# A change to a kernel

A Trainium2 kernel in raw Bass. Each change is traced through the code before it is run; then its result is given, and at the end why.

## The inputs

From the reference program:

~~~python
kernel_name = 'mk_flamingo_gated_d1_seqx_r4_f23f47'
~~~

The reference program's inputs, by name, type and shape:

~~~text
x: float32 [32, 112, 256]
ctx_1024: float32 [32, 375, 256]
g_xattn: float32 [1]
g_ffn: float32 [1]
L0_xattn_Wq: float32 [256, 256]
L0_xattn_bq: float32 [256]
L0_xattn_Wk: float32 [256, 256]
L0_xattn_bk: float32 [256]
L0_xattn_Wv: float32 [256, 256]
L0_xattn_bv: float32 [256]
L0_xattn_Wo: float32 [256, 256]
L0_xattn_bo: float32 [256]
L0_ffn_r1_w: float32 [128, 262]
L0_ffn_r1_b: float32 [128]
L0_ffn_r2_w: float32 [32, 128]
L0_ffn_w_up: float32 [32, 1024, 256]
L0_ffn_w_down: float32 [32, 256, 512]
L0_ffn_a_up: float32 [16, 256, 256]
L0_ffn_a_down: float32 [16, 256, 128]
~~~

## The kernel

This version passes the check below. Parts that the changes do not touch are left out, as marked.

~~~python
from contextlib import ExitStack
import numpy as np
import concourse.bass as bass
from concourse import mybir
F32 = mybir.dt.float32
BF16 = mybir.dt.bfloat16
I32 = mybir.dt.int32
ALU = mybir.AluOpType
ACT = mybir.ActivationFunctionType
X = mybir.AxisListType.X
NB, T, C = 32, 112, 256
NH, DH = 16, 16
WINDOW = 128
assert T <= WINDOW
GB = 4
NG = NB // GB
NT = GB * T
HU = 4
NU = NH // HU
GU = GB * NU
VE = DH + 1
NE, NGRP, INTER, AINTER = 32, 16, 512, 128
HID = 128
NST = 6
TOKENS = NB * T
CAP = int(1.25 * TOKENS / NE)
HC = CAP // 2
ROW = C + NE + 1
BIG = float(1 << 20)
NCH, CHB = 4, NB // 4
DIGITS, DBITS, ROUNDS, CANDS = 3, 10, 5, 3
ABOVE = float(2 << DBITS)
KE = INTER // 128
KD = KE + 1
WE_COLS = 2 * 2 * INTER + KE * C
WA_COLS = 2 * 2 * AINTER + C
SCALE = 0.05
TAB = {}
# ... lines 39 to 41 left out
    TAB[_name] = slice(_at, _at + _n)
    _at += _n
TAB_COLS = _at
def table():
# ... lines 46 to 54 left out
    t[:T, TAB["causal"]] = np.where(q[None, :] > q[:, None], -1e30, 0.0)
    t[:T, TAB["lower"]] = q[:, None] < q[None, :]
    t[:, TAB["rev"]] = NE - np.arange(NE)
    t[:, TAB["slot0"]] = CAP * np.arange(NE) + BIG
    t[:, TAB["parity"]] = (row[:, None] // DH) % 2 == np.arange(2)[None, :]
    t[:, TAB["chunk"]] = (row[:, None] % NE) == (row[None, :] % NE)
    return t
def search_table():
    cols = 1 + CANDS
    sign = np.array([1, 1, 1, -1], np.float32)
    steps = [4 ** (ROUNDS - 1 - r) for r in range(ROUNDS)] + [0]
    above = [sign * np.array([0] + [j * s - 0.5 for j in range(1, cols)]) for s in steps]
    t = np.zeros((128, (2 * ROUNDS + 3) * cols), np.float32)
    for r in range(ROUNDS):
        t[:, r * 2 * cols:(r * 2 + 1) * cols] = sign * steps[r]
        t[:, (r * 2 + 1) * cols:(r * 2 + 2) * cols] = above[r + 1]
    t[:, -3 * cols:-2 * cols] = sign + above[0]
    t[:, -2 * cols:-cols] = sign
    t[:, -cols:] = [0, CAP, CAP, 2 * CAP - TOKENS]
    return t
def wait(eng, sem, value):
    if not (isinstance(value, int) and value <= 0):
        eng.wait_ge(sem, value)
class Plain:
    def __init__(self, sem):
        self.sem = sem
    def __call__(self, eng):
        eng.sem_inc(self.sem, 1)
class Chain:
    def __init__(self, eng, sem):
        self.eng, self.sem, self.base, self.n = eng, sem, 0, 0
    def __call__(self, ins, then=None):
        self.n += 1
        ins.then_inc(self.sem, 1)
        self.eng.wait_ge(self.sem, self.base + self.n)
        if then:
            then(self.eng)
    def enter(self, trip, per_trip):
        self.outer = self.base + self.n
        self.base, self.n, self.per_trip = self.outer + trip * per_trip, 0, per_trip
    def leave(self, trips):
        assert self.n == self.per_trip, (self.sem, self.n, self.per_trip)
        self.base, self.n = self.outer + trips * self.per_trip, 0
FRONT = [(0, "K", 0), (2, "K", 1), (3, "V", 0), (5, "X", 0), (6, "X", 1), (7, "Q", 0), (8, "Q", 1), (13, "V", 1)]
OUT = sorted([(NU * b + 8, "A", b) for b in range(GB)] + [(NU * b + 9, "O", b) for b in range(GB)])
ROUTE = [(GU + 10, "T", 0), (GU + 11, "T", 1), (GU + 14, "S", 0), (GU + 15, "H", 0)]
KINDS = (FRONT, OUT, ROUTE)
FIRST = (0, 0, 1)
STEPS = GU
TURN, WEIGH, ATT = 2, 3, 3
ROTATE = (1, 5, 8, 10)
LN1_STATS, LN1_APPLY = 0, 3
LN2_APPLY, XF_STATS = 7, {9: ("mean",), 11: ("zeros0",), 12: ("zeros1",), 13: ("min", "max")}
def at_step(s, lag, front, own, prev):
    found = []
    for kind, items in enumerate(KINDS):
        for n, (when, what, j) in enumerate(items):
            when += lag
            if kind == 0:
                assert when < STEPS
                hit, back = front and when == s, -1
            else:
                hit, back = (own and when == s, 0) if when < STEPS else (prev and when - STEPS == s, 1)
            if hit:
                found.append((kind, back, what, j, n))
    return found
def unit_at(s, lag, own, prev):
    u = s - lag
    return [(0, u)] if u >= 0 and own and u < GU else [(1, u + GU)] if u < 0 and prev else []
BS, BT, BO, BM = (0, 1), (2, 3), 4, (5, 6, 7)
POOL_LINKS, DVE_LINKS = 22, 34
def signal(eng, ins, sem, value):
    ins.then_inc(sem, 1)
    eng.wait_ge(sem, value)
def build(nc, d):
    ctx = ExitStack()
    with ctx:
        program(nc, d, ctx)
def program(nc, d, ctx):
    def sb(name, shape, dt=F32):
        return ctx.enter_context(nc.sbuf_tensor(name, shape, dt))
    def sem(name):
        return ctx.enter_context(nc.semaphore(name))
    tab = sb("tab", [128, TAB_COLS])
    ident = tab[:, TAB["ident"]]
    xf_all = sb("xf_all", [T, NB, ROW])
    hpre = sb("hpre", [HID, TOKENS])
    we = [[sb(f"we{s}{j}", [128, WE_COLS]) for j in range(2)] for s in range(2)]
# ... lines 143 to 145 left out
    banks = [ctx.enter_context(nc.psum_tensor(f"bank{i}", [128, 512], F32)) for i in range(8)]
    ARENA = 25440
    arena = sb("arena", [128, ARENA])
    used = [0]
    def take(parts, shape, dt=F32):
        n = int(np.prod(shape))
        words = n if dt in (F32, I32) else (n + 1) // 2
        a = arena[:, used[0]:used[0] + words]
        used[0] += words
        assert used[0] <= ARENA, used[0]
        a = a if dt == F32 else a.bitcast(dt)
        names = "abcd"[:len(shape)]
        if len(shape) > 1:
            a = a.rearrange(f"p ({' '.join(names)}) -> p {' '.join(names)}", **dict(zip(names, shape)))
        return a[0:parts]
# ... lines 161 to 170 left out
    rs1, rs2, tmp4 = (take(T, [GB]) for _ in range(3))
    bns = take(T, [GB, 6])
    xn = take(T, [GB, C])
    xnt = take(128, [2, NT])
    proj = [take(128, [NT]) for _ in range(2)]
    prot = [take(128, [NT]) for _ in range(2)]
    qt = [take(128, [2, NT]) for _ in range(2)]
    kt = [take(128, [2, NT]) for _ in range(2)]
    kz = [take(128, [2, 8, T]) for _ in range(2)]
    vx = [take(T, [GB, NH, VE]) for _ in range(2)]
    nmx = [take(T, [HU]) for _ in range(2)]
    pr = [take(T, [HU, T]) for _ in range(2)]
    prt = [take(T, [HU, T]) for _ in range(2)]
    rden = take(T, [NH])
    att = take(T, [C])
    attt = take(128, [2, T])
    x1 = [take(T, [GB, C]) for _ in range(2)]
    xf = take(T, [GB, C])
    st = take(T, [GB, NST])
    xft = we[1][0][:, 0:2 * NT].rearrange("p (c t) -> p c t", c=2)
    stt = we[1][0][0:NST, 2 * NT:3 * NT]
    pcos = [we[1][1][:, i * NT:(i + 1) * NT] for i in range(2)]
    spj = [we[1][0][0:T, 3 * NT + i * C:3 * NT + (i + 1) * C] for i in range(2)]
    used[0] = 0
    prb, w0, w1, h1, h2 = (take(T, [NB, NE]) for _ in range(5))
    sc = take(T, [CHB, NCH, NE])
    sc_flat = sc.rearrange("p j c e -> p (j c e)")
    sc_turned = sc.rearrange("p j c e -> p c j e")
    col = [take(T, [NB]) for _ in range(8)]
    se = take(128, [CHB * T])
    F16 = mybir.dt.float16
    part_bits = [take(128, [CHB * T], I32) for _ in range(DIGITS)]
    part = [take(128, [CHB * T], F16) for _ in range(DIGITS)]
    live = [part[0]] + [take(128, [CHB * T], F16) for _ in range(DIGITS - 1)]
    over = take(128, [CHB * T], F16)
    junk = [take(128, [CHB * T], F16) for _ in range(CANDS)]
    srt = take(128, [(2 * ROUNDS + 3) * (1 + CANDS)])
    cand, base, passed = take(128, [1 + CANDS]), take(128, [1 + CANDS]), take(128, [1])
    reached = take(128, [CANDS])
    cnt = take(128, [CANDS])
    found, found_i = take(128, [DIGITS]), take(128, [DIGITS], I32)
    vb = take(128, [1])
    thd, thr, cgt = take(NE, [NE]), take(T, [NE]), take(T, [NE])
    ge = take(T, [2, NB, NE], BF16)
    inc = [take(T, [2, NB + 1, NE], BF16) for _ in range(2)]
    lowb, onesb = take(T, [T], BF16), take(T, [T], BF16)
    ones = take(128, [T])
    dest = take(T, [2, NB], I32)
    used[0] = 0
    xr = [take(HC, [2, ROW]) for _ in range(4)]
    xet = [take(128, [2, CAP]) for _ in range(2)]
    th = [take(128, [CAP]) for _ in range(2)]
    gs = [take(128, [CAP]) for _ in range(2)]
    hh = [take(128, [KD, CAP]) for _ in range(2)]
    yt = [take(128, [2, CAP]) for _ in range(2)]
    yr = [take(HC, [2, C]) for _ in range(2)]
    fill = hpre[0:HC, 0:2 * ROW].rearrange("p (s c) -> p s c", s=2)
    zero = hpre[0:HC, 2 * ROW:2 * ROW + 2 * C].rearrange("p (s c) -> p s c", s=2)
    s_tab, s_first, s_const = sem("tables_in"), sem("first_weights_in"), sem("weights_in")
    s_filled, s_gl = sem("filling_made"), sem("gates_in")
    s_fo = sem("filling_out")
    s_setup, s_gate = sem("vector_setup"), sem("gates_ready")
    s_xin = sem("x_in")
    s_ctx = [sem("ctx_in0"), sem("ctx_in1")]
    s_mv1, s_rs1, s_xn, s_xnt = sem("mean1"), sem("rstd1"), sem("xn_ready"), sem("xnt_ready")
    s_xb = sem("bias_added")
    s_m = [sem("front_written"), sem("out_written"), sem("route_written")]
    s_mf = [sem("front_read"), sem("out_read"), sem("route_read")]
    s_proj, s_rot, s_rope, s_kz, s_v = (sem(n) for n in ("proj_ready", "rotated", "roped", "kz_ready", "v_ready"))
# ... lines 240 to 247 left out
    s_dve, s_act, s_pool = sem("vector_chain"), sem("scalar_chain"), sem("pool_chain")
# ... lines 249 to 252 left out
    GV = {}
# ... lines 254 to 263 left out
    def attention_done(eng):
        for s, v in GV.items():
            eng.wait_ge(s, v)
    def groups(eng_fori, body, chain=None, per_trip=0):
        body(-1, 1, True, False, False)
        body(0, 0, True, True, False)
        with eng_fori(0, (NG - 2) // 2) as i:
            if chain:
                chain.enter(i, per_trip)
            body(2 * i + 1, 1, True, True, True, i + 2)
            body(2 * i + 2, 0, True, True, True, i + 2)
            if chain:
                chain.leave((NG - 2) // 2)
        body(NG - 1, 1, False, True, True)
        body(NG, 0, False, False, True)
    w_sem = [sem("experts_in0"), sem("experts_in1")]
    s_pair = sem("pair_done")
    s_xs, s_xr = sem("rows_dispatched"), [sem(f"xr_in{i}") for i in range(4)]
    s_added = sem("rows_added")
    def load_pair(p, slot):
        for j in range(2):
            nc.sync.dma_start(we[slot][j][:], d["w_experts"][2 * p + j]).then_inc(w_sem[slot], 16)
        nc.sync.dma_start(wa[slot][:], d["w_adapters"][p]).then_inc(w_sem[slot], 16)
    s_h, s_lg, s_sub, s_e = sem("gelu_ready"), sem("logits_ready"), sem("logits_shifted"), sem("exp_of_logits")
    s_dig, s_ones, s_scr, s_set = sem("digits_in"), sem("ones_ready"), sem("scores_by_token"), sem("scores_turned")
    s_cnt, s_tot, s_thd, s_thr = sem("chunk_counts"), sem("totals"), sem("thresholds"), sem("thresholds_spread")
    s_ge, s_inc, s_slot, s_dest = sem("compared"), sem("prefix_ready"), sem("slots_counted"), sem("destinations")
    s_cand = sem("candidates")
    def routing_scalar(act):
# ... lines 293 to 295 left out
        act.wait_ge(s_sub, 1)
        nc.scalar.activation(w0, w0, ACT.Exp).then_inc(s_e, 1)
        act.wait_ge(s_set, 1)
        nc.scalar.copy(se[:, 0:GB * T], banks[2][:, 0:GB * T])
        nc.scalar.copy(se[:, GB * T:], banks[3][:, 0:GB * T]).then_inc(s_set, 1)
        for k in range(DIGITS):
            with nc.scalar.Fori(0, ROUNDS) as r:
                act.wait_ge(s_cand, (ROUNDS + 1) * k + r + 1)
                nc.scalar.activation(junk[2], live[k], ACT.Sign, bias=cand[:, 3:4],
                                     accum_out=cnt[:, 2:3]).then_inc(s_cnt, 1)
    def routing_tensor(pe):
        attention_done(pe)
        for b in range(NB):
            pe.wait_ge(s_h, b // GB + 1)
            last = nc.tensor.matmul(banks[b // 16][0:T, (b % 16) * NE:(b % 16 + 1) * NE],
                                    hpre[:, b * T:(b + 1) * T], r2t[:], start=True, stop=True)
        last.then_inc(s_lg, 1)
        pe.wait_ge(s_scr, 1)
        for j in range(CHB):
            last = nc.tensor.transpose(banks[2 + j // GB][:, (j % GB) * T:(j % GB + 1) * T],
                                       sc_flat[:, j * 128:(j + 1) * 128], ident[0:T, 0:T])
        last.then_inc(s_set, 1)
        with nc.tensor.Fori(0, DIGITS * ROUNDS) as r:
            pe.wait_ge(s_cnt, 2 * r + 2)
            nc.tensor.matmul(banks[4][:, 0:CANDS], tab[:, TAB["chunk"]], cnt, start=True, stop=True).then_inc(s_tot, 1)
        pe.wait_ge(s_thd, 1)
        nc.tensor.matmul(banks[5][0:T, 0:NE], ones[0:NE], thd, start=True, stop=True).then_inc(s_thr, 1)
        pe.wait_ge(s_ge, 1)
        pe.wait_ge(s_inc, 1)
        for w in range(2):
            for q in range(2):
                out = banks[2 * w + q][0:T, :]
                nc.tensor.matmul(out, lowb, ge[:, w, q * 16:(q + 1) * 16, :], start=True, stop=False)
                nc.tensor.matmul(out, onesb, inc[1][:, w, q * 16:(q + 1) * 16, :], start=False, stop=True)
        nc.tensor.matmul(banks[6][0:T, 0:NE], onesb, inc[1][:, 0, NB, :], start=True, stop=True).then_inc(s_slot, 1)
    def routing_vector(dve, link):
        attention_done(dve)
        over_b = lambda a: a.unsqueeze(1).to_broadcast([T, NB, NE])
        over_e = lambda a: a.unsqueeze(2).to_broadcast([T, a.shape[1], NE])
        rev = over_b(tab[0:T, TAB["rev"]])
        nc.vector.memset(ones, 1.0).then_inc(s_ones, 1)
        nc.vector.memset(onesb, 1.0).then_inc(s_ones, 1)
        nc.vector.tensor_copy(lowb, tab[0:T, TAB["lower"]]).then_inc(s_ones, 1)
        for i in range(2):
            link(nc.vector.memset(inc[i][:, :, 0, :], 0.0))
        dve.wait_ge(s_lg, 1)
        for q in range(2):
            lg = banks[q][0:T, :].rearrange("p (b e) -> p b e", e=NE)
            link(nc.vector.tensor_reduce(col[0][:, q * 16:(q + 1) * 16], lg, X, ALU.max))
            link(nc.vector.tensor_tensor(w0[:, q * 16:(q + 1) * 16, :], lg, over_e(col[0][:, q * 16:(q + 1) * 16]),
                                         ALU.subtract))
        dve.sem_inc(s_sub, 1)
        dve.wait_ge(s_e, 1)
        link(nc.vector.tensor_reduce(col[1], w0, X, ALU.add))
        link(nc.vector.reciprocal(col[2], col[1]))
        link(nc.vector.tensor_tensor(prb, w0, over_e(col[2]), ALU.mult))
        def choose(values, top, hit):
            link(nc.vector.tensor_reduce(top, values, X, ALU.max))
            link(nc.vector.tensor_tensor(w1, values, over_e(top), ALU.is_equal))
            link(nc.vector.tensor_tensor(w1, w1, rev, ALU.mult))
            link(nc.vector.tensor_reduce(col[3], w1, X, ALU.max))
            link(nc.vector.tensor_tensor(hit, w1, over_e(col[3]), ALU.is_equal))
        choose(prb, col[4], h1)
        link(nc.vector.scalar_tensor_tensor(w0, h1, -2.0, prb, ALU.mult, ALU.add))
        choose(w0, col[5], h2)
        link(nc.vector.tensor_tensor(w1, h1, h2, ALU.add))
        link(nc.vector.tensor_tensor(w0, prb, w1, ALU.mult))
        link(nc.vector.tensor_copy(sc_turned, w0))
        dve.sem_inc(s_scr, 1)
        link(nc.vector.tensor_scalar(w1, w1, -1.0, None, ALU.add))
        dve.wait_ge(s_set, 1)
        link(nc.vector.tensor_tensor(sc_turned, w0, w1, ALU.add))
        link(nc.vector.tensor_tensor(col[6], col[4], col[5], ALU.add))
        link(nc.vector.reciprocal(col[7], col[6]))
        link(nc.vector.tensor_scalar(col[7], col[7], gates[0:T, 2:3], None, ALU.mult))
        link(nc.vector.tensor_tensor(col[4], col[4], col[7], ALU.mult))
        link(nc.vector.tensor_tensor(col[5], col[5], col[7], ALU.mult))
        link(nc.vector.tensor_tensor(w0, h1, over_e(col[4]), ALU.mult))
        link(nc.vector.tensor_tensor(w1, h2, over_e(col[5]), ALU.mult))
        link(nc.vector.tensor_tensor(xf_all[:, :, C:C + NE], w0, w1, ALU.add))
        dve.wait_ge(s_dig, 16)
        dve.wait_ge(s_set, 2)
        cols = 1 + CANDS
        for k in range(DIGITS):
            shift = DBITS * (DIGITS - 1 - k)
            last = nc.vector.tensor_scalar(part_bits[k], se.bitcast(I32), shift, (1 << DBITS) - 1,
                                           ALU.logical_shift_right, ALU.bitwise_and)
        link(last)
        for k in range(DIGITS):
            last = nc.vector.tensor_scalar(part[k], part_bits[k], 1.0, None, ALU.add)
        link(last)
        for k in range(DIGITS):
            if k:
                top = found[:, k - 1:k]
                nc.vector.tensor_scalar(over, live[k - 1], top, ABOVE, ALU.is_gt, ALU.mult)
                link(nc.vector.scalar_tensor_tensor(live[k], live[k - 1], top, part[k], ALU.is_equal, ALU.mult))
                link(nc.vector.tensor_tensor(live[k], live[k], over, ALU.add))
            link(nc.vector.tensor_copy(cand, srt[:, 2 * ROUNDS * cols:(2 * ROUNDS + 1) * cols]))
            dve.sem_inc(s_cand, 1)
            with nc.vector.Fori(0, ROUNDS) as r:
                link.enter(r, 4)
                for j in range(CANDS - 1):
                    last = nc.vector.tensor_scalar(junk[j], live[k], cand[:, 1 + j:2 + j], None, ALU.is_ge, ALU.add,
                                                   accum_out=cnt[:, j:j + 1])
                link(last)
                dve.sem_inc(s_cnt, 1)
                link(nc.vector.scalar_tensor_tensor(base, srt[:, (2 * ROUNDS + 1) * cols:(2 * ROUNDS + 2) * cols],
                                                    cand[:, 0:1], srt[:, bass.ds((2 * r + 1) * cols, cols)],
                                                    ALU.mult, ALU.add))
                dve.wait_ge(s_tot, ROUNDS * k + r + 1)
                link(nc.vector.scalar_tensor_tensor(reached, banks[4][:, 0:CANDS], 0.0,
                                                    srt[:, (2 * ROUNDS + 2) * cols + 1:(2 * ROUNDS + 3) * cols],
                                                    ALU.add, ALU.is_ge, accum_out=passed))
                link(nc.vector.scalar_tensor_tensor(cand, srt[:, bass.ds(2 * r * cols, cols)], passed, base,
                                                    ALU.mult, ALU.add))
                dve.sem_inc(s_cand, 1)
                link.leave(ROUNDS)
            link(nc.vector.tensor_copy(found[:, k:k + 1], cand[:, 0:1]))
        link(nc.vector.tensor_scalar(found_i, found, -1.0, None, ALU.add))
        for k in range(DIGITS - 1):
            last = nc.vector.tensor_scalar(found_i[:, k:k + 1], found_i[:, k:k + 1], DBITS * (DIGITS - 1 - k), None,
                                           ALU.logical_shift_left)
        link(last)
        link(nc.vector.tensor_tensor(vb.bitcast(I32), found_i[:, 0:1], found_i[:, 1:2], ALU.bitwise_or))
        link(nc.vector.tensor_tensor(vb.bitcast(I32), vb.bitcast(I32), found_i[:, 2:3], ALU.bitwise_or))
        link(nc.vector.tensor_scalar(thd, ident[0:NE, 0:NE], vb[0:NE, 0:1], None, ALU.mult))
        dve.sem_inc(s_thd, 1)
        dve.wait_ge(s_thr, 1)
        link(nc.vector.tensor_copy(thr, banks[5][0:T, 0:NE]))
        tb = thr.unsqueeze(1).unsqueeze(1).to_broadcast([T, NCH, CHB, NE])
        for w, op in ((0, ALU.is_gt), (1, ALU.is_equal)):
            for c in range(NCH):
                rows = slice(c * CHB, (c + 1) * CHB)
                link(nc.vector.tensor_tensor(ge[:, w, rows, :], sc[:, :, c, :],
                                             thr.unsqueeze(1).to_broadcast([T, CHB, NE]), op))
        dve.sem_inc(s_ge, 1)
        src, step = ge, 1
        for n in range(5):
            dst = inc[(n + 1) % 2]
            s_ = src[:, :, 1:, :] if n else ge
            link(nc.vector.tensor_copy(dst[:, :, 1:1 + step, :], s_[:, :, 0:step, :]))
            for w in range(2):
                link(nc.vector.tensor_tensor(dst[:, w, 1 + step:, :], s_[:, w, step:, :],
                                             s_[:, w, 0:NB - step, :], ALU.add))
            src, step = dst, 2 * step
        dve.sem_inc(s_inc, 1)
        dve.wait_ge(s_slot, 1)
        link(nc.vector.tensor_copy(cgt, banks[6][0:T, 0:NE]))
        for q in range(2):
            rows = slice(q * 16, (q + 1) * 16)
            pg = banks[q][0:T, :].rearrange("p (b e) -> p b e", e=NE)
            pq = banks[2 + q][0:T, :].rearrange("p (b e) -> p b e", e=NE)
            link(nc.vector.tensor_tensor(w0[:, rows, :], ge[:, 0, rows, :], pg, ALU.mult))
            link(nc.vector.tensor_tensor(w1[:, rows, :], cgt.unsqueeze(1).to_broadcast([T, 16, NE]), pq, ALU.add))
        link(nc.vector.tensor_tensor(w1, w1, ge[:, 1], ALU.mult))
        link(nc.vector.tensor_tensor(w0, w0, w1, ALU.add))
        link(nc.vector.tensor_tensor(w1, ge[:, 0], ge[:, 1], ALU.add))
        link(nc.vector.scalar_tensor_tensor(w1, w1, -BIG, w0, ALU.mult, ALU.add))
        link(nc.vector.tensor_scalar(w0, w0, float(CAP), BIG, ALU.is_ge, ALU.mult))
        link(nc.vector.tensor_tensor(w0, w0, w1, ALU.add))
        link(nc.vector.tensor_tensor(w0, w0, over_b(tab[0:T, TAB["slot0"]]), ALU.add))
        for k, hit in enumerate((h1, h2)):
            link(nc.vector.tensor_tensor(w1, w0, hit, ALU.mult))
            link(nc.vector.tensor_reduce(col[0], w1, X, ALU.add))
            link(nc.vector.tensor_copy(dest[:, k, :], col[0]))
        dve.sem_inc(s_dest, 1)
    s_xet, s_xrt, s_up, s_th, s_hh, s_yt, s_yts, s_yw, s_yr = (sem(n) for n in (
        "xet_ready", "rows_turned", "up_done", "tanh_ready", "hidden_ready", "down_done", "yt_ready",
        "y_turned", "y_ready"))
    s_gs = sem("gated")
    LAST = NE - 4
    def experts_sync(sp):
        def load_rows(e, slot):
            nc.sync.dma_start(xr[slot], d["slots"][e]).then_inc(s_xr[slot], 16)
        sp.wait_ge(s_xs, 16 * 2 * NB)
        for e in range(4):
            load_rows(e, e)
        with nc.sync.Fori(0, NE // 4 - 1) as i:
            for s in range(2):
                sp.wait_ge(s_pair, 2 * i + s + 1)
                load_pair(2 * i + s + 2, s)
                sp.wait_ge(s_added, 32 * (4 * i + 2 * s + 2))
                for j in range(2):
                    load_rows(4 * i + 4 + 2 * s + j, 2 * s + j)
    def experts_pool(pool, link):
        attention_done(pool)
        pool.wait_ge(s_dest, 1)
        pool.wait_ge(s_fo, 16 * (NE + 1))
        slots = d["slots_flat"]
        for b in range(NB):
            for k in range(2):
                nc.gpsimd.indirect_dma_start(slots, bass.IndirectOffsetOnAxis(ap=dest[:, k, b:b + 1], axis=0),
                                             xf_all[:, b, :], None, bounds_check=NE * CAP - 1,
                                             oob_is_err=False).then_inc(s_xs, 16)
        def expert(e, j):
            pool.wait_ge(s_yr, e + 1)
            wait(pool, s_added, 32 * e)
            plain(pool)
            for h in range(2):
                nc.gpsimd.indirect_dma_start(d["out"], bass.IndirectOffsetOnAxis(
                    ap=xr[j][:, h, ROW - 1:ROW].bitcast(I32), axis=0), yr[j % 2][:, h, :], None,
                    compute_op=ALU.add).then_inc(s_added, 16)
        for j in range(4):
            expert(j, j)
        with nc.gpsimd.Fori(1, NE // 4) as i:
            for j in range(4):
                expert(4 * i + j, j)
        pool.wait_ge(s_added, 32 * NE)
    def experts_scalar(act):
        def expert(e, j):
            act.wait_ge(s_xrt, e + 1)
            wait(act, s_up, KD * (e - 1))
            nc.scalar.copy(xet[j % 2].rearrange("p c t -> p (c t)"), banks[4][:, 0:2 * CAP]).then_inc(s_xet, 1)
            for k in range(KD):
                n, m = KD * e + k, KD * j + k
                act.wait_ge(s_up, n + 1)
                wait(act, s_gs, n - 1)
                nc.scalar.activation(th[m % 2], banks[m % 4][:, 0:CAP], ACT.Tanh, scale=0.5).then_inc(s_th, 1)
            act.wait_ge(s_yt, e + 1)
            wait(act, s_yw, e - 1)
            nc.scalar.copy(yt[j % 2][:, 0, :], banks[5][:, 0:CAP])
            nc.scalar.copy(yt[j % 2][:, 1, :], banks[6][:, 0:CAP]).then_inc(s_yts, 1)
        for j in range(4):
            expert(j, j)
        with nc.scalar.Fori(1, NE // 4) as i:
            for j in range(4):
                expert(4 * i + j, j)
    def experts_vector(dve, link):
        def turned(e, j):
            dve.wait_ge(s_yw, e + 1)
            wait(dve, s_added, 32 * (e - 1))
            for h in range(2):
                last = nc.vector.tensor_scalar(yr[j % 2][:, h, :], banks[7][0:HC, h * C:(h + 1) * C],
                                               xr[j][:, h, bass.ds(C + e, 1)], None, ALU.mult)
            last.then_inc(s_yr, 1)
        def expert(e, j):
            for k in range(KD):
                n, m = KD * e + k, KD * j + k
                dve.wait_ge(s_th, n + 1)
                signal(dve, nc.vector.scalar_tensor_tensor(gs[m % 2], th[m % 2], 1.0, banks[m % 4][:, 0:CAP],
                                                           ALU.add, ALU.mult), s_gs, n + 1)
                if k == 0:
                    wait(dve, s_yt, e - 1)
                if k < KE:
                    nc.vector.tensor_tensor(hh[j % 2][:, k, :], gs[m % 2], banks[m % 4][:, CAP:2 * CAP],
                                            ALU.mult).then_inc(s_hh, 1)
                else:
                    nc.vector.scalar_tensor_tensor(hh[j % 2][:, k, :], gs[m % 2], SCALE,
                                                   banks[m % 4][:, CAP:2 * CAP], ALU.mult,
                                                   ALU.mult).then_inc(s_hh, 1)
            turned(e, j)
        for j in range(4):
            expert(j, j)
        with nc.vector.Fori(1, NE // 4) as i:
            for j in range(4):
                expert(4 * i + j, j)
    def experts_tensor(pe):
        def turn_rows(e, j, loads):
            pe.wait_ge(s_xr[j], 16 * loads)
            wait(pe, s_xet, e)
            for c in range(2):
                for h in range(2):
                    last = nc.tensor.transpose(banks[4][:, c * CAP + h * HC:c * CAP + (h + 1) * HC],
                                               xr[j][:, h, c * 128:(c + 1) * 128], ident[0:HC, 0:HC])
            last.then_inc(s_xrt, 1)
        def up(e, j, k):
            n, m = KD * e + k, KD * j + k
            wait(pe, s_hh, n - 3)
            w, width, at = (we[j // 2][j % 2], INTER, k * 128) if k < KE else (wa[j // 2], AINTER, 0)
            for part in range(2):
                for c in range(2):
                    col0 = c * 2 * width + part * width + at
                    last = nc.tensor.matmul(banks[m % 4][:, part * CAP:(part + 1) * CAP], w[:, col0:col0 + 128],
                                            xet[j % 2][:, c, :], start=(c == 0), stop=(c == 1))
            last.then_inc(s_up, 1)
        def down(e, j, k):
            pe.wait_ge(s_hh, KD * e + k + 1)
            if k == 0:
                wait(pe, s_yts, e)
            w, col0 = (we[j // 2][j % 2], 4 * INTER + k * C) if k < KE else (wa[j // 2], 4 * AINTER)
            for o in range(2):
                last = nc.tensor.matmul(banks[5 + o][:, 0:CAP], w[:, col0 + o * 128:col0 + (o + 1) * 128],
                                        hh[j % 2][:, k, :], start=(k == 0), stop=(k == KD - 1))
            if k == KD - 1:
                last.then_inc(s_yt, 1)
        def turn_back(e, j):
            pe.wait_ge(s_yts, e + 1)
            wait(pe, s_yr, e)
            for h in range(2):
                for o in range(2):
                    last = nc.tensor.transpose(banks[7][0:HC, h * C + o * 128:h * C + (o + 1) * 128],
                                               yt[j % 2][:, o, h * HC:(h + 1) * HC], ident)
            last.then_inc(s_yw, 1)
        def four(i, loads, first, last_four):
            for j in range(4):
# ... lines 591 to 604 left out
                if j % 2 == 1:
                    pe.wait_ge(s_yt, e + 1)
                    pe.sem_inc(s_pair, 1)
                turn_back(e, j)
        turn_rows(0, 0, 1)
        four(0, 1, True, False)
        with nc.tensor.Fori(1, NE // 4 - 1) as i:
            four(i, i + 1, False, False)
        four(NE // 4 - 1, NE // 4, False, True)
    @block.sync
    def _(sp):
# ... lines 616 to 619 left out
        nc.sync.dma_start(xin, x_rows[:, 0:GB, :]).then_inc(s_xin, 16)
        nc.sync.dma_start(tab[:], d["table"]).then_inc(s_tab, 16)
        nc.sync.dma_start(gbo, d["bo"].partition_broadcast(T)).then_inc(s_first, 16)
        nc.sync.dma_start(bvb, d["bv"].partition_broadcast(T)).then_inc(s_const, 16)
        for dst, name in ((wv, "wv"), (wq, "wq"), (wo, "wo"), (r1t, "r1t"), (r1s, "r1s"), (r1b, "r1b"),
                          (r2t[:], "r2t")):
            nc.sync.dma_start(dst, d[name]).then_inc(s_const, 16)
        def fill_slots():
            sp.wait_ge(s_filled, 2)
            with nc.sync.Fori(0, NE) as e:
                nc.sync.dma_start(d["slots"][e], fill).then_inc(s_fo, 16)
            nc.sync.dma_start(d["out"][TOKENS:TOKENS + CAP, :].rearrange("(s p) c -> p s c", p=HC),
                              zero).then_inc(s_fo, 16)
        def group(g, par, front, own, prev, _=1):
            if front and own:
# ... lines 635 to 642 left out
                plain(sp)
                nc.sync.dma_start(xin, x_rows[:, bass.ds(GB * (g + 1), GB), :]).then_inc(s_xin, 16)
                if not prev:
                    fill_slots()
                    load_pair(0, 0)
            if prev:
                wait(sp, s_x1, GB * g)
                plain(sp)
                nc.sync.dma_start(o_rows[:, bass.ds(GB * (g - 1), GB), :], x1[1 - par]).then_inc(s_xout, 16)
            if prev:
                wait(sp, s_ln2a, g)
                plain(sp)
                nc.sync.dma_start(xf_all[:, bass.ds(GB * (g - 1), GB), 0:C], xf).then_inc(s_xfc, 16)
        sp.sem_inc(s_xfc, 1)
        groups(nc.sync.Fori, group)
        attention_done(sp)
        load_pair(1, 1)
        nc.sync.dma_start(srt, d["search"]).then_inc(s_dig, 16)
        experts_sync(sp)
    @block.gpsimd
    def _(pool):
        link = Chain(pool, s_pool)
# ... lines 665 to 671 left out
        def ln1_rstd(n):
            wait(pool, s_mv1, n + 1)
            plain(pool)
            link(nc.gpsimd.tensor_scalar(tmp4, mv1[:, :, 1], 1e-5, None, ALU.add))
            signal(pool, nc.gpsimd.tensor_tensor(rs1, tmp4, half_pow[:, 0:4], ALU.pow), s_rs1, n + 1)
        def add_bias(n, par):
            wait(pool, s_xin, 16 * (n + 1))
            pool.wait_ge(s_gate, 2)
            wait(pool, s_ln2a, n - 1)
            wait(pool, s_xout, 16 * (n - 1))
            signal(pool, nc.gpsimd.tensor_tensor(x1[par], xin, gbo.unsqueeze(1).to_broadcast([T, GB, C]),
                                                 ALU.add), s_xb, n + 1)
        def rope(n, par, z):
            wait(pool, s_rot, 4 * n + z + 1)
            link(nc.gpsimd.tensor_tensor(prot[z % 2].rearrange("p (b t) -> p b t", b=GB),
                                         prot[z % 2].rearrange("p (b t) -> p b t", b=GB),
                                         tab[:, TAB["sin"]].unsqueeze(1).to_broadcast([128, GB, T]), ALU.mult))
            if z < 2:
                wait(pool, s_kz, 4 * GB * (n - 1))
                dst = kt[par][:, z, :]
            else:
                wait(pool, s_s, GU * (n - 1))
                dst = qt[par][:, z - 2, :]
            signal(pool, nc.gpsimd.tensor_tensor(dst, pcos[z % 2], prot[z % 2], ALU.add), s_rope, 4 * n + z + 1)
        def spread(n, par, b):
            if b == 0:
                wait(pool, s_rope, 4 * n + 2)
            wait(pool, s_s, GU * n + NU * (b - 1))
            for r in range(4):
                rows = slice(32 * r, 32 * r + 32)
                signal(pool, nc.gpsimd.tensor_tensor(
                    kz[b % 2][rows, :, 2 * r:2 * r + 2, :],
                    kt[par][rows, :, b * T:(b + 1) * T].unsqueeze(2).to_broadcast([32, 2, 2, T]),
                    tab[rows, TAB["parity"]].unsqueeze(1).unsqueeze(3).to_broadcast([32, 2, 2, T]),
                    ALU.mult), s_kz, 4 * (GB * n + b) + r + 1)
        def ln2_rstd(r):
            wait(pool, s_ln2, r + 1)
            plain(pool)
            link(nc.gpsimd.tensor_scalar(tmp4, mv2[:, :, 1], 1e-5, None, ALU.add))
            signal(pool, nc.gpsimd.tensor_tensor(rs2, tmp4, half_pow[:, 0:4], ALU.pow), s_rs2, r + 1)
        def router_stats(r):
            wait(pool, s_mean, r + 1)
            plain(pool)
            link(nc.gpsimd.tensor_scalar(tmp4, mv3[:, :, 1], float(C) / (C - 1), None, ALU.mult))
            link(nc.gpsimd.tensor_tensor(st[:, :, 1], tmp4, half_pow[:, 4:8], ALU.pow))
            link(nc.gpsimd.tensor_tensor(tmp4, mv3[:, :, 0], mv3[:, :, 0], ALU.mult))
            link(nc.gpsimd.tensor_tensor(tmp4, tmp4, mv3[:, :, 1], ALU.add), plain)
            link(nc.gpsimd.tensor_scalar(tmp4, tmp4, float(C), None, ALU.mult))
            signal(pool, nc.gpsimd.tensor_tensor(st[:, :, 4], tmp4, half_pow[:, 4:8], ALU.pow), s_st, r + 1)
        def group(g, par, front, own, prev, _=1):
# ... lines 722 to 752 left out
    def _(act):
# ... lines 754 to 756 left out
        def item(q, par, kind, what, j, n):
            src = banks[BM[kind]]
            wait(act, s_m[kind], len(KINDS[kind]) * q + n + 1)
            if what == "X":
                if j == 0:
                    wait(act, s_proj, 4 * q)
                nc.scalar.copy(xnt[:, :, 2 * j * T:2 * (j + 1) * T],
                               src[:, 0:4 * T].rearrange("p (c t) -> p c t", c=2)).then_inc(s_xnt, 1)
                act.wait_ge(s_xnt, 2 * q + j + 1)
                act.sem_inc(s_mf[kind], 1)
            elif what in "KQ":
                z = j + (2 if what == "Q" else 0)
                wait(act, s_rot, 4 * q + z - 1)
                nc.scalar.activation(proj[z % 2], src[:, 0:NT], ACT.Identity, bias=bqk[:, z:z + 1],
                                     scale=1.0 if z < 2 else DH ** -0.5).then_inc(s_proj, 1)
                act.wait_ge(s_proj, 4 * q + z + 1)
                act.sem_inc(s_mf[kind], 1)
            elif what == "T":
                nc.scalar.copy(xft[:, :, 2 * j * T:2 * (j + 1) * T],
                               src[:, 0:4 * T].rearrange("p (c t) -> p c t", c=2)).then_inc(s_xft, 1)
                act.wait_ge(s_xft, 3 * q + j + 1)
                act.sem_inc(s_mf[kind], 1)
            elif what == "S":
                nc.scalar.copy(stt, src[0:NST, 0:NT]).then_inc(s_xft, 1)
                act.wait_ge(s_xft, 3 * q + 3)
                act.sem_inc(s_mf[kind], 1)
            elif what == "A":
                wait(act, s_x1, GB * q + j)
                nc.scalar.copy(attt, src[:, 0:2 * T].rearrange("p (c t) -> p c t", c=2)).then_inc(s_attt, 1)
                act.wait_ge(s_attt, GB * q + j + 1)
                act.sem_inc(s_mf[kind], 1)
# ... lines 788 to 791 left out
        def group(g, par, front, own, prev, _=1):
# ... lines 793 to 813 left out
    def _(dve):
        link = Chain(dve, s_dve)
        for par in range(2):
            nc.vector.memset(vx[par], 1.0).then_inc(s_setup, 1)
        dve.wait_ge(s_tab, 16)
        nc.vector.tensor_copy(identb, tab[0:T, TAB["ident"]][:, 0:T]).then_inc(s_setup, 1)
        nc.vector.tensor_copy(causalb, tab[0:T, TAB["causal"]]).then_inc(s_setup, 1)
        dve.wait_ge(s_setup, 4)
        dve.wait_ge(s_gate, 1)
        dve.wait_ge(s_first, 16 * 3)
        nc.vector.tensor_scalar(gates[:, 2:3], gates[:, 1:2], 0.5, None, ALU.mult).then_inc(s_setup, 1)
        nc.vector.tensor_scalar(gbo, gbo, gates[0:T, 0:1], None, ALU.mult).then_inc(s_gate, 1)
        nc.vector.tensor_scalar(bqk[:, 2:4], bqk[:, 2:4], DH ** -0.5, None, ALU.mult).then_inc(s_gate, 1)
        def ln1_stats(n):
            wait(dve, s_xin, 16 * (n + 1))
            wait(dve, s_xn, n)
            for b in range(GB):
                last = nc.vector.bn_stats(bns[:, b, :], xin[:, b, :])
            link(last, plain)
            for b in range(GB):
                last = nc.vector.bn_aggr(mv1[:, b, :], bns[:, b, :])
            link(last)
            dve.sem_inc(s_mv1, 1)
        def ln1_apply(n):
            wait(dve, s_rs1, n + 1)
            wait(dve, s_xnt, 2 * n)
            for b in range(GB):
                last = nc.vector.tensor_scalar(xn[:, b, :], xin[:, b, :], mv1[:, b, 0:1], rs1[:, b:b + 1],
                                               ALU.subtract, ALU.mult)
            signal(dve, last, s_xn, n + 1)
        def rotate(n, z):
            wait(dve, s_proj, 4 * n + z + 1)
            wait(dve, s_rope, 4 * n + z - 1)
            plain(dve)
            nc.vector.stream_shuffle(prot[z % 2], proj[z % 2],
                                     mask=[i + DH // 2 if i % DH < DH // 2 else i - DH // 2 for i in range(32)])
            nc.vector.tensor_tensor(pcos[z % 2].rearrange("p (b t) -> p b t", b=GB),
                                    proj[z % 2].rearrange("p (b t) -> p b t", b=GB),
                                    tab[:, TAB["cos"]].unsqueeze(1).to_broadcast([128, GB, T]),
                                    ALU.mult).then_inc(s_rot, 1)
        def values(q, par, j, kind, n):
            wait(dve, s_m[kind], len(KINDS[kind]) * q + n + 1)
            wait(dve, s_pv, GU * (q - 1))
            nc.vector.tensor_tensor(
                vx[par][:, 2 * j:2 * j + 2, :, 0:DH],
                banks[BM[kind]][0:T, 0:2 * C].rearrange("p (b h d) -> p b h d", b=2, h=NH),
                bvb.rearrange("p (h d) -> p h d", h=NH).unsqueeze(1).to_broadcast([T, 2, NH, DH]),
                ALU.add).then_inc(s_v, 1)
            dve.wait_ge(s_v, 2 * q + j + 1)
            dve.sem_inc(s_mf[kind], 1)
# ... lines 864 to 878 left out
        def ln2_apply(r, par):
            wait(dve, s_rs2, r + 1)
            wait(dve, s_xfc, 1 + 16 * r)
            for b in range(GB):
                last = nc.vector.tensor_scalar(xf[:, b, :], x1[par][:, b, :], mv2[:, b, 0:1], rs2[:, b:b + 1],
                                               ALU.subtract, ALU.mult)
            signal(dve, last, s_ln2a, r + 1)
# ... lines 886 to 911 left out
        def group(g, par, front, own, prev, _=1):
            for s in range(STEPS):
# ... lines 914 to 921 left out
                if own:
                    wait(dve, s_s, GU * g + s + 1)
                    nc.vector.tensor_reduce(nmx[s % 2], banks[BS[s % 2]][0:T, 0:HU * T].rearrange(
                        "p (h k) -> p h k", h=HU), X, ALU.max, negate=True).then_inc(s_mx, 1)
                for back, u in unit_at(s, TURN, own, prev):
                    if u % 2 == 0:
# ... lines 928 to 950 left out
    def _(pe):
# ... lines 952 to 1001 left out
        def scores(g, par, s):
            b, k = s // NU, s % NU
            out = banks[BS[s % 2]][0:T, 0:HU * T]
            if s == 0:
                wait(pe, s_rope, 4 * (g + 1))
            if k == 0:
                wait(pe, s_kz, 4 * (GB * g + b + 1))
            nc.tensor.matmul(out, identb, causalb.unsqueeze(1).to_broadcast([T, HU, T]), start=True, stop=False)
            t, h = divmod(HU * k, 8)
            nc.tensor.matmul(out, qt[par][:, t, b * T:(b + 1) * T], kz[b % 2][:, t, h:h + HU, :],
                             start=False, stop=True).then_inc(s_s, 1)
        def turn(q, u):
            wait(pe, s_exp, GU * q + u + 1)
            wait(pe, s_pte[u % 2], GU // 2 * q + u // 2)
            for j in range(HU):
                last = nc.tensor.transpose(banks[BT[u % 2]][0:T, j * T:(j + 1) * T], pr[u % 2][:, j, :],
                                           ident[0:T, 0:T])
            last.then_inc(s_ptr, 1)
        def weigh(q, par, u):
            b, k = u // NU, u % NU
            if u == 0:
                wait(pe, s_v, 2 * (q + 1))
            if k == 0:
                wait(pe, s_att, GB * q + b)
            wait(pe, s_pte[u % 2], GU // 2 * q + u // 2 + 1)
            for j in range(HU):
                h = HU * k + j
                last = nc.tensor.matmul(banks[BO][0:T, h * VE:(h + 1) * VE], prt[u % 2][:, j, :],
                                        vx[par][:, b, h, :], start=True, stop=True)
            last.then_inc(s_pv, 1)
# ... lines 1032 to 1050 left out
def kernel(**inputs):
# ... lines 1052 to 1078 left out
    d = {n[:-3]: nc.dram_tensor(n, v.shape, mybir.dt.from_np(v.dtype), kind="ExternalInput").ap()
         for n, v in arrays.items()}
    d["out"] = nc.dram_tensor("rows_out", (TOKENS + CAP, C), F32, kind="ExternalOutput").ap()
    slots = nc.dram_tensor("slots", (NE * CAP, ROW), F32).ap()
# ... lines 1083 to 1088 left out
~~~

## The check

Each version is built for the chip and then run in the instruction-level simulator with its race detector on. The run must end, and the outputs must be finite and agree with the reference within bounds. A version can fail by a data race, a semaphore race, a deadlock, NaN or inf, wrong values, a read of memory that it has not written, or a refusal by the build. The simulator fills memory that was never written with NaN and refuses most reads of bytes that still belong to an earlier tile.

## Change 1, to the kernel above

~~~diff
--- before.py
+++ after.py
@@ -192,7 +192,7 @@
     pcos = [we[1][1][:, i * NT:(i + 1) * NT] for i in range(2)]
     spj = [we[1][0][0:T, 3 * NT + i * C:3 * NT + (i + 1) * C] for i in range(2)]
     used[0] = 0
-    prb, w0, w1, h1, h2 = (take(T, [NB, NE]) for _ in range(5))
+    prb, w0, w1, h1, h2, w2 = (take(T, [NB, NE]) for _ in range(6))
     sc = take(T, [CHB, NCH, NE])
     sc_flat = sc.rearrange("p j c e -> p (j c e)")
     sc_turned = sc.rearrange("p j c e -> p c j e")
@@ -211,8 +211,9 @@
     found, found_i = take(128, [DIGITS]), take(128, [DIGITS], I32)
     vb = take(128, [1])
     thd, thr, cgt = take(NE, [NE]), take(T, [NE]), take(T, [NE])
-    ge = take(T, [2, NB, NE], BF16)
-    inc = [take(T, [2, NB + 1, NE], BF16) for _ in range(2)]
+    ge = take(T, [2, NE, NB], BF16)
+    inc = take(T, [2, NE, NB], BF16)
+    fresh = take(T, [2, NE, NB], BF16)
     lowb, onesb = take(T, [T], BF16), take(T, [T], BF16)
     ones = take(128, [T])
     dest = take(T, [2, NB], I32)
@@ -320,14 +321,15 @@
             nc.tensor.matmul(banks[4][:, 0:CANDS], tab[:, TAB["chunk"]], cnt, start=True, stop=True).then_inc(s_tot, 1)
         pe.wait_ge(s_thd, 1)
         nc.tensor.matmul(banks[5][0:T, 0:NE], ones[0:NE], thd, start=True, stop=True).then_inc(s_thr, 1)
+        part_of = lambda a, w, q: a[:, w, :, q * 16:(q + 1) * 16].rearrange("p e b -> p b e")
         pe.wait_ge(s_ge, 1)
         pe.wait_ge(s_inc, 1)
         for w in range(2):
             for q in range(2):
                 out = banks[2 * w + q][0:T, :]
-                nc.tensor.matmul(out, lowb, ge[:, w, q * 16:(q + 1) * 16, :], start=True, stop=False)
-                nc.tensor.matmul(out, onesb, inc[1][:, w, q * 16:(q + 1) * 16, :], start=False, stop=True)
-        nc.tensor.matmul(banks[6][0:T, 0:NE], onesb, inc[1][:, 0, NB, :], start=True, stop=True).then_inc(s_slot, 1)
+                nc.tensor.matmul(out, lowb, part_of(ge, w, q), start=True, stop=False)
+                nc.tensor.matmul(out, onesb, part_of(inc, w, q), start=False, stop=True)
+        nc.tensor.matmul(banks[6][0:T, 0:NE], onesb, inc[:, 0, :, NB - 1], start=True, stop=True).then_inc(s_slot, 1)
     def routing_vector(dve, link):
         attention_done(dve)
         over_b = lambda a: a.unsqueeze(1).to_broadcast([T, NB, NE])
@@ -335,9 +337,9 @@
         rev = over_b(tab[0:T, TAB["rev"]])
         nc.vector.memset(ones, 1.0).then_inc(s_ones, 1)
         nc.vector.memset(onesb, 1.0).then_inc(s_ones, 1)
-        nc.vector.tensor_copy(lowb, tab[0:T, TAB["lower"]]).then_inc(s_ones, 1)
-        for i in range(2):
-            link(nc.vector.memset(inc[i][:, :, 0, :], 0.0))
+        nc.vector.tensor_scalar(lowb, tab[0:T, TAB["lower"]], -1.0, None, ALU.add).then_inc(s_ones, 1)
+        link(nc.vector.memset(fresh, 1.0))
+        link(nc.vector.memset(fresh[:, :, :, 0], 0.0))
         dve.wait_ge(s_lg, 1)
         for q in range(2):
             lg = banks[q][0:T, :].rearrange("p (b e) -> p b e", e=NE)
@@ -392,24 +394,22 @@
                 link(nc.vector.tensor_tensor(live[k], live[k], over, ALU.add))
             link(nc.vector.tensor_copy(cand, srt[:, 2 * ROUNDS * cols:(2 * ROUNDS + 1) * cols]))
             dve.sem_inc(s_cand, 1)
-            with nc.vector.Fori(0, ROUNDS) as r:
-                link.enter(r, 4)
+            for r in range(ROUNDS):
                 for j in range(CANDS - 1):
                     last = nc.vector.tensor_scalar(junk[j], live[k], cand[:, 1 + j:2 + j], None, ALU.is_ge, ALU.add,
                                                    accum_out=cnt[:, j:j + 1])
                 link(last)
                 dve.sem_inc(s_cnt, 1)
                 link(nc.vector.scalar_tensor_tensor(base, srt[:, (2 * ROUNDS + 1) * cols:(2 * ROUNDS + 2) * cols],
-                                                    cand[:, 0:1], srt[:, bass.ds((2 * r + 1) * cols, cols)],
+                                                    cand[:, 0:1], srt[:, (2 * r + 1) * cols:(2 * r + 2) * cols],
                                                     ALU.mult, ALU.add))
                 dve.wait_ge(s_tot, ROUNDS * k + r + 1)
                 link(nc.vector.scalar_tensor_tensor(reached, banks[4][:, 0:CANDS], 0.0,
                                                     srt[:, (2 * ROUNDS + 2) * cols + 1:(2 * ROUNDS + 3) * cols],
                                                     ALU.add, ALU.is_ge, accum_out=passed))
-                link(nc.vector.scalar_tensor_tensor(cand, srt[:, bass.ds(2 * r * cols, cols)], passed, base,
+                link(nc.vector.scalar_tensor_tensor(cand, srt[:, 2 * r * cols:(2 * r + 1) * cols], passed, base,
                                                     ALU.mult, ALU.add))
                 dve.sem_inc(s_cand, 1)
-                link.leave(ROUNDS)
             link(nc.vector.tensor_copy(found[:, k:k + 1], cand[:, 0:1]))
         link(nc.vector.tensor_scalar(found_i, found, -1.0, None, ALU.add))
         for k in range(DIGITS - 1):
@@ -426,39 +426,39 @@
         for w, op in ((0, ALU.is_gt), (1, ALU.is_equal)):
             for c in range(NCH):
                 rows = slice(c * CHB, (c + 1) * CHB)
-                link(nc.vector.tensor_tensor(ge[:, w, rows, :], sc[:, :, c, :],
+                link(nc.vector.tensor_tensor(ge[:, w, :, rows].rearrange("p e b -> p b e"), sc[:, :, c, :],
                                              thr.unsqueeze(1).to_broadcast([T, CHB, NE]), op))
         dve.sem_inc(s_ge, 1)
-        src, step = ge, 1
-        for n in range(5):
-            dst = inc[(n + 1) % 2]
-            s_ = src[:, :, 1:, :] if n else ge
-            link(nc.vector.tensor_copy(dst[:, :, 1:1 + step, :], s_[:, :, 0:step, :]))
-            for w in range(2):
-                link(nc.vector.tensor_tensor(dst[:, w, 1 + step:, :], s_[:, w, step:, :],
-                                             s_[:, w, 0:NB - step, :], ALU.add))
-            src, step = dst, 2 * step
+        flat = lambda a: a.rearrange("p w e b -> p (w e b)")
+        link(nc.vector.tensor_tensor_scan(flat(inc), flat(fresh), flat(ge), 0.0, ALU.mult, ALU.add))
         dve.sem_inc(s_inc, 1)
         dve.wait_ge(s_slot, 1)
         link(nc.vector.tensor_copy(cgt, banks[6][0:T, 0:NE]))
-        for q in range(2):
-            rows = slice(q * 16, (q + 1) * 16)
-            pg = banks[q][0:T, :].rearrange("p (b e) -> p b e", e=NE)
-            pq = banks[2 + q][0:T, :].rearrange("p (b e) -> p b e", e=NE)
-            link(nc.vector.tensor_tensor(w0[:, rows, :], ge[:, 0, rows, :], pg, ALU.mult))
-            link(nc.vector.tensor_tensor(w1[:, rows, :], cgt.unsqueeze(1).to_broadcast([T, 16, NE]), pq, ALU.add))
-        link(nc.vector.tensor_tensor(w1, w1, ge[:, 1], ALU.mult))
-        link(nc.vector.tensor_tensor(w0, w0, w1, ALU.add))
-        link(nc.vector.tensor_tensor(w1, ge[:, 0], ge[:, 1], ALU.add))
-        link(nc.vector.scalar_tensor_tensor(w1, w1, -BIG, w0, ALU.mult, ALU.add))
-        link(nc.vector.tensor_scalar(w0, w0, float(CAP), BIG, ALU.is_ge, ALU.mult))
-        link(nc.vector.tensor_tensor(w0, w0, w1, ALU.add))
-        link(nc.vector.tensor_tensor(w0, w0, over_b(tab[0:T, TAB["slot0"]]), ALU.add))
-        for k, hit in enumerate((h1, h2)):
-            link(nc.vector.tensor_tensor(w1, w0, hit, ALU.mult))
-            link(nc.vector.tensor_reduce(col[0], w1, X, ALU.add))
-            link(nc.vector.tensor_copy(dest[:, k, :], col[0]))
-        dve.sem_inc(s_dest, 1)
+        for c in range(NCH):
+            rows = slice(c * CHB, (c + 1) * CHB)
+            at = slice((c % 2) * CHB * NE, (c % 2 + 1) * CHB * NE)
+            pg = banks[c // 2][0:T, at].rearrange("p (b e) -> p b e", e=NE)
+            pq = banks[2 + c // 2][0:T, at].rearrange("p (b e) -> p b e", e=NE)
+            gec = [ge[:, w, :, rows].rearrange("p e b -> p b e") for w in range(2)]
+            every = lambda a: a.unsqueeze(1).to_broadcast([T, CHB, NE])
+            w0c, w1c, w2c = w0[:, rows, :], w1[:, rows, :], w2[:, rows, :]
+            nc.vector.tensor_tensor(w0c, gec[0], pg, ALU.mult)
+            nc.vector.tensor_tensor(w2c, gec[0], gec[1], ALU.add)
+            link(nc.vector.tensor_tensor(w1c, every(cgt), pq, ALU.add))
+            link(nc.vector.tensor_tensor(w1c, w1c, gec[1], ALU.mult))
+            link(nc.vector.tensor_tensor(w0c, w0c, w1c, ALU.add))
+            nc.vector.scalar_tensor_tensor(w1c, w2c, -BIG, w0c, ALU.mult, ALU.add)
+            link(nc.vector.tensor_scalar(w2c, w0c, float(CAP), BIG, ALU.is_ge, ALU.mult))
+            link(nc.vector.tensor_tensor(w1c, w1c, w2c, ALU.add))
+            link(nc.vector.tensor_tensor(w1c, w1c, every(tab[0:T, TAB["slot0"]]), ALU.add))
+            nc.vector.tensor_tensor(w0c, w1c, h1[:, rows, :], ALU.mult)
+            link(nc.vector.tensor_tensor(w2c, w1c, h2[:, rows, :], ALU.mult))
+            nc.vector.tensor_reduce(col[0][:, rows], w0c, X, ALU.add)
+            link(nc.vector.tensor_reduce(col[1][:, rows], w2c, X, ALU.add))
+            for k in range(2):
+                last = nc.vector.tensor_copy(dest[:, k, rows], col[k][:, rows])
+            link(last)
+            dve.sem_inc(s_dest, 1)
     s_xet, s_xrt, s_up, s_th, s_hh, s_yt, s_yts, s_yw, s_yr = (sem(n) for n in (
         "xet_ready", "rows_turned", "up_done", "tanh_ready", "hidden_ready", "down_done", "yt_ready",
         "y_turned", "y_ready"))
@@ -479,10 +479,11 @@
                     load_rows(4 * i + 4 + 2 * s + j, 2 * s + j)
     def experts_pool(pool, link):
         attention_done(pool)
-        pool.wait_ge(s_dest, 1)
         pool.wait_ge(s_fo, 16 * (NE + 1))
         slots = d["slots_flat"]
         for b in range(NB):
+            if b % CHB == 0:
+                pool.wait_ge(s_dest, b // CHB + 1)
             for k in range(2):
                 nc.gpsimd.indirect_dma_start(slots, bass.IndirectOffsetOnAxis(ap=dest[:, k, b:b + 1], axis=0),
                                              xf_all[:, b, :], None, bounds_check=NE * CAP - 1,
~~~

### Trace

1. The diff in order.
 - Arena: `w2` is added (1024 words). `ge` goes from [2,NB,NE] to [2,NE,NB]. The two `inc` buffers become one [2,NE,NB], and `fresh` is new.
 - `routing_tensor`: moving operands go through `part_of`; the bank 6 total reads `inc[:, 0, :, NB - 1]`.
 - `routing_vector` setup: `lowb` becomes lower minus 1; `fresh` is set; the zero rows of `inc` go away.
 - Digit search: the Vector `Fori` becomes a Python loop; `enter`/`leave` are removed.
 - `ge` writes are strided; the five prefix steps become one scan into `inc`.
 - Slot arithmetic: four chunks of 8 batches over `w0,w1,w2`, banks 0-3, `col[0]`, `col[1]`, `dest`; `s_dest` is raised four times.
 - `experts_pool`: a wait on `s_dest` at b = 0, 8, 16, 24.

2. Arena. Does it fit? The routing layout in words: 6144 + sc 1024 + col 256 + se 896 + part_bits 2688 + part 1344 + live 896 + over 448 + junk 1344 + srt 52 + small tiles 22 + thd/thr/cgt 96 + ge 1024 + inc 1024 + fresh 1024 + lowb/onesb 112 + ones 112 + dest 64 = 18570. The limit is 25440, so it fits easily.

3. Does the shifted layout collide with the expert buffers that restart at word 0? CAP is 140, HC 70, ROW 289. `xr` ends at 2312, `xet` 2872, `th` 3152, `gs` 3432, `hh` 4832, `yt` 5392, `yr` 6416. They cover `prb,w0,w1,h1,h2,w2` and the start of `sc`, but not `dest`. The first write is the `xr` load, after `sp.wait_ge(s_xs, 16 * 2 * NB)`. That needs the dispatches of b = 24..31, which need `s_dest` 4, raised after the last chunk's `link(last)`. The other expert writes follow `s_xr` through PE. Closed by the s_dest, s_xs, s_xr chain. Attention's use of the same words is fenced by `attention_done(dve)` ahead of the memsets.

4. `fresh`: `link(memset(fresh, 1.0))` is awaited before `link(memset(fresh[:, :, :, 0], 0.0))`, so the overlapping writes are ordered and every element is written. `inc` no longer needs initial zeros, because the scan writes all 2048 elements and no border row remains.

5. Strided `ge`. For c = 0 rows are 0..7; the view `ge[:, w, :, rows]` turned to [T, 8, 32] has steps 1 and 32. `sc[:, :, c, :]` is [T, 8, 32] with batch c*8 + j, as before. For c = 3 rows are 24..31. Four chunks and two w fill all 2048 elements, each linked, before the scan. Partitions still come from dim 0, and only element steps changed.

6. Scan. `flat` runs over w, e, b with b innermost and contiguous. State = fresh * state + ge: at b = 0 fresh is 0, so state = ge[0]; at b = 1 it is ge[0]+ge[1]; at b = 31 the full sum. At the next expert it resets. Thus `inc` is an inclusive prefix over batches. Can bf16 lose counts? Values are at most 32 and exact. Both sources and the output start at partition 0, so the quadrant hazard does not arise. Would the builder object to a bf16 scan output? The Trainium skill does not say; nothing printed refuses it. The old code's adds also wrote bf16 counts.

7. Does inclusive `inc` still give exclusive slots? `lower` is 1 where k < m, so `lowb` is 0 there and -1 where k >= m. The first matmul gives minus the count of tokens k >= m in batch b; the second gives all hits in batches 0..b. The sum is hits in earlier batches plus hits with k < m in b. For m = 0, b = 0: -n + n = 0. For m = 111, b = 31: total minus the token's own hit. That equals the old exclusive count, with small integers exact in fp32 PSUM.

8. The bank 6 total uses `inc[:, 0, :, 31]`, the inclusive total of the "greater" hits, equal to the former entry NB. `part_of` gives [T,16,32] in p, b, e order, so bank 2w+q column (b%16)*32+e is unchanged. Each bank's first matmul has `start=True` and covers 512 columns; the second adds to the same columns. As the Trainium skill's PSUM page has it, the start clears the bank's bits and the next matmul accumulates. PE waits for `s_ge` and `s_inc`; `lowb` and `onesb` precede linked Vector instructions that the same chain covers.

9. Unrolled search. k = 0, r = 0: the initial candidate raises `s_cand` to 1, Scalar waits for 1, PE waits for `s_cnt` 2, Vector waits for `s_tot` 1. r = 4: `s_tot` 5, and `s_cand` goes to 6. k = 1 starts by raising 7, which Scalar awaits as 6*1+0+1. Last, k = 2, r = 4: Scalar awaits 17, Vector `s_tot` 15, final `s_cand` 18. The other engines' hardware loops have separate sequencers. Table slices are the same columns with static r. `Chain` counts four links per trip in `n`, so dropping both `enter` and `leave` keeps the numbers; no stale base remains.

10. Chunk arithmetic. c = 0: bank 0 columns 0..255, b = 0..7. c = 1: bank 0 columns 256..511, b = 8..15. c = 3: banks 1 and 3, second half, b = 24..31. Each instruction takes at most one PSUM input. Values: w0 = ge0*pg + ge1*(cgt+pq); w1 = w0 - BIG*(ge0+ge1); w2 = BIG where w0 >= CAP; w1 + w2 + slot0, then masked by h1 and h2 and reduced. That is the old formula.

11. Is a missing wait a read-after-write? `w0c` and `w2c` are issued unwaited, then `w1c` is linked; the later reads of `w0c` and `w2c` follow that wait. Vector's queue is strict FIFO by the Trainium skill's PSUM page, and the printed `for b` loops signal only their last instruction in the same way. The unlinked `w1c = w2c * -BIG + w0c` is followed by a linked one before `w1c` is read. The unlinked product `w0c` and reduce `col[0]` are each followed by a linked partner. No direct read-after-write is left bare.

12. One write-after-read is bare: the unlinked `scalar_tensor_tensor(w1c, w2c, -BIG, w0c, ...)` reads `w2c`, and the next `tensor_scalar(w2c, w0c, ...)` overwrites it. Can the write overtake the read? The Vector page says the next op does not start until the pipe empties, with the caution that this is no visibility fence and that unheld ops start earlier. The measured failures are stale reads after writes. Here the earlier op consumes its inputs in stream order ahead of the later op's writes on one FIFO datapath; both run the same 256-element order. So the values hold; whether the detector counts a same-engine write-after-read is the residual doubt.

13. `s_dest`: Vector alone raises it to 1, 2, 3, 4, after each chunk's awaited copies. Pool awaits 1 at b = 0 and 4 at b = 24, and reads `dest[:, k, b:b+1]` of finished chunks while Vector writes other columns. `xf_all` is complete before the search. Vector never waits for Pool here, so there is no cycle. The `s_fo` wait still precedes the first scatter.

14. PE does not write banks 0-6 again until `s_xr`, after `s_dest` 4, so Vector's chunked PSUM reads meet no writer. Weighing: layouts, prefix algebra and counts all close. The riskiest new access is the overwrite of `w2c`, closed by Vector's in-order stream, then the bf16 scan. The forecast is a pass, with a race report as the main alternative.

Verdict before the run: it passes the check (chance of passing: 78 in 100).

### Result

The version failed with a data race.

~~~text
RaceCondition: Single-core race (core 0)
WRITE(arena) without proper synchronization with prior op READ(arena) which is DVE instruction #879, but this WRITE is only synchronized with DVE instructions through #878.
Prior Instruction I-3924 : DVE TensorScalarPtr wait:S[vector_chain]>=260 out=[dt.float32@arena_set+2048:[[25440, 112], [1, 256]]] in=[dt.float32@arena_set+5120:[[25440, 112], [1, 256]], -1048576, dt.float32@arena_set+1024:[[25440, 112], [1, 256]]] op0=AluOpType.mult reverse0=False op1=AluOpType.add reverse1=False apply_transpose=False is_tensor_scalar_addr=False is_scalar_tensor_tensor=True is_tensor_tensor_scan=False negate_second_output=False 
Current Instruction I-3925 : DVE TensorScalarPtr out=[dt.float32@arena_set+5120:[[25440, 112], [1, 256]]] in=[dt.float32@arena_set+1024:[[25440, 112], [1, 256]], 140, 1048576] op0=AluOpType.is_ge reverse0=False op1=AluOpType.mult reverse1=False apply_transpose=False is_tensor_scalar_addr=False is_scalar_tensor_tensor=False is_tensor_tensor_scan=False negate_second_output=False  update:S[vector_chain]++1
~~~

## Trying a fix

Step 12 names this fault: #879 (I-3924) reads `w2c` at arena word 5120, and I-3925 overwrites those 256 words, synchronized only through #878. In-order issue does not satisfy the detector; linking the reader supplies the wait. No other printed chunk line repeats the slip.

~~~diff
--- before.py
+++ after.py
@@ -448,5 +448,5 @@
             link(nc.vector.tensor_tensor(w1c, w1c, gec[1], ALU.mult))
             link(nc.vector.tensor_tensor(w0c, w0c, w1c, ALU.add))
-            nc.vector.scalar_tensor_tensor(w1c, w2c, -BIG, w0c, ALU.mult, ALU.add)
+            link(nc.vector.scalar_tensor_tensor(w1c, w2c, -BIG, w0c, ALU.mult, ALU.add))
             link(nc.vector.tensor_scalar(w2c, w0c, float(CAP), BIG, ALU.is_ge, ALU.mult))
             link(nc.vector.tensor_tensor(w1c, w1c, w2c, ALU.add))
~~~

The wait covers the read of `w2c` before its overwrite. It adds four links, one per chunk, outside any `enter`/`leave` count, and takes no arena words. The other unlinked chunk writes each have a linked partner before their next conflicting access. The later chunks repeat this order on other columns. What remains is a value error in the prefix or slots, or a race hidden later in the dispatch; both look unlikely from the code. Chance of passing: 91 in 100.

The patched version passed the check.

The run confirms that awaiting the multiply-add clears the reported race and that no second fault was hidden behind it; the patched version was not run on a chip. The patch cures the fault in each of the four chunks. Another place to mend, untested, is the mask's destination: `prb` is no longer read by then and could hold it.

## Why change 1 failed

The deciding rule comes from the message: a Vector write over bytes that an earlier Vector instruction reads needs a wait or an explicit drain covering that read; queue order does not count. Before the change, `link(nc.vector.scalar_tensor_tensor(w1, w1, -BIG, w0, ALU.mult, ALU.add))` gave that wait ahead of the overwrite of `w0`.

Chip harm is unclear: the Trainium skill measures stale reads after same-engine writes and says an unheld Vector instruction starts earlier.

The trace in hindsight. Step 12 went wrong. It found the very pair and then closed it with "the values hold", leaving the detector as a "residual doubt", and step 14 called it closed "by Vector's in-order stream". Two things were assumed: that order on one Vector queue counts as synchronization, and that both instructions walk the same element order. The second is unsupported. The Trainium skill's VectorE page lets a single-source fp32 SBUF `tensor_scalar` run in a mode that writes the second half concurrently with the first, while the two-source reader goes at one element per cycle.

The printed code gave the warning. The diff removes a linked multiply-add and adds an unlinked one, though in both the next instruction overwrites one of its inputs.

Step 11 listed the same unlinked instruction, but checked only its output `w1c`, not its input `w2c`. The other unlinked instructions it passed stand unchanged in the patched version, which passes, so those closings agree with the simulator.

To carry over. When `link` is dropped from a Vector instruction, check its inputs as well as its output against the following instructions up to the next wait that covers it: an overwrite of an input needs a completion wait or an explicit drain, because the simulator's race detector does not accept Vector queue order.
